# A change to a kernel

A Trainium2 kernel in raw Bass. Each change is traced through the code before it is run; then its result is given, and at the end why.

## The inputs

From the reference program:

~~~python
kernel_name = 'mk_xattn_seq_d1_seqx_r4_9cd3ae'
~~~

The reference program's inputs, by name, type and shape:

~~~text
x: float32 [8, 256, 512]
ctx_2048: float32 [8, 256, 512]
mask_BxS2_bf1: bool [8, 256]
L0_xattn_ln1_w: float32 [512]
L0_xattn_ln1_b: float32 [512]
L0_xattn_q_w: float32 [512, 512]
L0_xattn_q_b: float32 [512]
L0_xattn_k_w: float32 [512, 512]
L0_xattn_k_b: float32 [512]
L0_xattn_v_w: float32 [512, 512]
L0_xattn_v_b: float32 [512]
L0_xattn_cproj_w: float32 [512, 512]
L0_xattn_cproj_b: float32 [512]
L0_xattn_ln2_w: float32 [512]
L0_xattn_ln2_b: float32 [512]
L0_xattn_fc_w: float32 [512, 2048]
L0_xattn_fc_b: float32 [2048]
L0_xattn_proj_w: float32 [2048, 512]
L0_xattn_proj_b: float32 [512]
~~~

## The kernel

This version passes the check below. Parts that the changes do not touch are left out, as marked.

~~~python
import concourse.bass as bass
from concourse import mybir
from contextlib import ExitStack
fp32 = mybir.dt.float32
fp32r = mybir.dt.float32r
bf16 = mybir.dt.bfloat16
fp16 = mybir.dt.float16
u8 = mybir.dt.uint8
ALU = mybir.AluOpType
ACT = mybir.ActivationFunctionType
AX = mybir.AxisListType
def xattn_kernel(nc, x, ctx_in, mask, ln1_w, ln1_b, q_w, q_b, k_w, k_b, v_w, v_b, c_w, c_b,
                 ln2_w, ln2_b, fc_w, fc_b, proj_w, proj_b, out):
    B, LQ, D = x.shape
    LK = ctx_in.shape[1]
    H, HD = 16, 32
    INNER = fc_w.shape[1]
    P = 128
    KT = D // P
    TT = LQ // P
    KC = LK // P
    GH = P // HD
    NG = H // GH
    GROUPS = B * NG
    FT = INNER // P
    CH = 4
    CW = CH * P
    CHUNKS = B * LQ // CW
    VW = 1 + 3 * HD
    VW_LO = 1 + 2 * HD
    SCALE = float(HD) ** -0.5
    EPS = 1e-5
    PSHIFT = 7.5
    MASKED = float(2.0 ** 127)
    MAXROWS = 3 * HD + 1
    SUBROWS = 3 * HD + 3
    SCALE32 = float(mybir_f32(SCALE))
    ctx = ExitStack()
    with ctx:
        def sb(name, shape, dt, offset):
            return nc.alloc_sbuf_tensor_at(name, shape, dt, offset=offset)
        BASE = 16512
        KB = 1024
# ... lines 44 to 46 left out
        cols = sb("cols", [P, 6 * KT + FT], fp32, C0 + 512)
        maskcol = sb("maskcol", [P, B * KC], fp32, C0 + 704)
# ... lines 49 to 54 left out
        maskbias = sb("maskbias", [P, KC], fp32, C0 + 992)
# ... lines 56 to 63 left out
        att_t = sb("att_t", [P, 2, KT, LQ], fp32r, A2)
        p32 = sb("p32", [P, 2, 2 * LQ], fp32, A2 + 8 * KB)
        p_hi = sb("p_hi", [P, 8, 2 * LQ], fp16, A2 + 12 * KB)
        p_lo = sb("p_lo", [P, 8, 2 * LQ], fp16, A2 + 20 * KB)
        vparts = sb("vparts", [P, KC, H, VW], bf16, A2 + 28 * KB)
        A3 = R0 + 131 * KB
        xs = sb("xs", [P, 2, KT, LQ], fp32r, A3)
        cs = sb("cs", [P, 2, KT, LK], fp32r, A3 + 8 * KB)
        ctx_sb = sb("ctx_sb", [P, KC, D], fp32, A3 + 16 * KB)
        xn = sb("xn", [P, TT, D], fp32, A3 + 20 * KB)
        x_t = sb("x_t", [P, KT, LQ], fp32, A3 + 20 * KB)
        qk = sb("qk", [P, 4, LQ], fp32r, A3 + 24 * KB)
        v32 = sb("v32", [P, KC, D], fp32, A3 + 28 * KB)
        A4 = A3 + 32 * KB
        att = sb("att", [P, TT, D], fp32, A4)
        vb_bc = sb("vb_bc", [P, D], fp32, A4 + 4 * KB)
        cb_bc = sb("cb_bc", [P, D], fp32, A4 + 6 * KB)
        A5 = A4 + 8 * KB
        negm = sb("negm", [P, TT, GH], fp32, A5)
        m12 = sb("m12", [P, TT, 3 * GH], fp32r, A5 + 32)
        rl = sb("rl", [P, TT, H], fp32, A5 + 160)
        mrow = sb("mrow", [3 * GH, LQ], fp32r, A5 + 288)
        mrow_raw = sb("maskrow_raw", [B, LK], u8, A5 + 288 + KB)
        maskrow = sb("maskrow", [B, 2, LK], fp32, A5 + 544 + KB)
# ... lines 88 to 98 left out
        mask_rows = nc.dram_tensor("mask_rows", [B, 2, LK], fp32, kind="Internal").ap()
        qk_rows = nc.dram_tensor("qk_rows", [2, HD, GH, 4, LQ], fp32, kind="Internal").ap()
        LN1W, LN1B, QB, KB_, LN2W, LN2B, FCB = [KT * i for i in range(7)]
        psum = ctx.enter_context(nc.psum_tensor("psum", [P, 8, 512], fp32))
        ST, MX, PV, MS = 0, 2, 4, 6
        ACC, FC, TR = (0, 1, 6, 7), 2, 4
        def turned(c, t):
            return psum[:, (FC if isinstance(c, int) and c == 0 else TR) + t % 2, :]
        names = """x_loaded ctx_loaded ln1_loaded qkb_loaded small_loaded mlp_columns_loaded mask_stored out_stored
            ident_zero ident_ready pool_consts zeros_ready mask_ready maskbias_ready
            wq_loaded wk_loaded wv_loaded wc_loaded w_hi_qk w_hi_act w_lo_dve w_lo_pool
            qk_proj x_tr ctx_tr max_mm st_mm pv_mm m_tr att_tr v_proj c_proj
            x_affine qk_hi_done qk_lo_done p_hi_done p_lo_done mrow_ready att_hi_done att_lo_done
            v_cast v_rest v_split v_added max_taken m_hi_done m_lo_done pv_taken att_normed hidden_added
            ln_stats ln_mv ln_var ln_rstd x_normed cb_added x_hi_done x_lo_done ctx_hi_done ctx_lo_done
            qk_stored stack_filled0 stack_filled1 m_stored
            w2_hi w2_lo fc_mm proj_mm y_tr y_affine y_normed y_hi_done y_lo_done h_done h_hi_done h_lo_done
            pb_loaded pb_added out_added y_stats y_mv y_var y_rstd""".split()
        s = {n: ctx.enter_context(nc.semaphore(n)) for n in names}
        w2_loaded = [ctx.enter_context(nc.semaphore(f"w2_loaded{i}")) for i in range(FT)]
        stack_filled = [s["stack_filled0"], s["stack_filled1"]]
        SMALL = 4 * 16
        FILLS = (3 + 1) * 16
        def wait(eng, sem, value):
            if not isinstance(value, int) or value > 0:
                eng.wait_ge(s[sem] if isinstance(sem, str) else sem, value)
        def batch(b):
            return not isinstance(b, int) or 0 <= b < B
        def group(G):
            return not isinstance(G, int) or 0 <= G < GROUPS
        USES = [("qk", 0), ("ctx", 0), ("ctx", 1), ("m", 0), ("c", 1),
                ("qk", 1), ("m", 1), ("att", 0), ("att", 1), ("v", 0),
                ("qk", 2), ("m", 2), ("v", 1),
                ("qk", 3), ("m", 3), ("x", 0), ("x", 1), ("c", 0)]
        def emptied(it, kind, n):
            if kind in ("qk", "m"):
                G = it * NG + n + (3 if kind == "qk" else 1)
                if not group(G):
                    return None
                return ("qk_lo_done", (G + 1) * 2) if kind == "qk" else ("mrow_ready", G + 1)
            b = it + {"v": 1, "att": -1, "c": -1 - n, "x": 2, "ctx": 1}[kind]
            if not batch(b):
                return None
            return {"v": ("v_added", b * 2 + (n + 1)), "att": ("att_lo_done", b * 2 + (n + 1)),
                    "c": ("hidden_added", b * 2 + (n + 1)), "x": ("x_affine", b * 4 + 2 * (n + 1)),
                    "ctx": ("ctx_lo_done", b * 2 + (n + 1))}[kind]
        def bank_of(it, kind, n):
            k = USES.index((kind, n))
            for back in range(k - 2, k - 2 - 2 * len(USES), -2):
                before = emptied(it + back // len(USES), *USES[back % len(USES)])
                if before:
                    wait(nc.tensor, *before)
                    break
            return psum[:, MS + k % 2, :]
        def in_bank(kind, n):
            return psum[:, MS + USES.index((kind, n)) % 2, :]
        def iterations(eng, step, weights=None, tail=None):
            for g in range(2, NG):
                step(-2, g)
            step(-1, 0)
            if weights:
                weights()
            for g in range(1, NG):
                step(-1, g)
            for it in (0, 1):
                for g in range(NG):
                    step(it, g)
            with eng.Fori(2, B - 2) as it:
                for g in range(NG):
                    step(it, g)
            for it in (B - 2, B - 1, B):
                for g in range(NG):
                    step(it, g)
                    if tail and it >= B - 1:
                        tail(it, g)
            step(B + 1, 0)
        def chunks(eng, body):
            body(0, True)
            with eng.Fori(1, CHUNKS - 1) as c:
                body(c, False)
            body(CHUNKS - 1, False)
        def has_next(c):
            return not isinstance(c, int) or c < CHUNKS - 1
        def hidden_tile(j):
            if isinstance(j, int):
                return hidden[:, j, :]
            return hidden[:, bass.ds(j, 1), :].rearrange("p o d -> p (o d)")
        def fills_upto(G, parity):
            if isinstance(G, int):
                return (G // 2 + 1) * FILLS if G >= 0 else 0
            return (G - parity) * (FILLS // 2) + FILLS
        block = ctx.enter_context(nc.Block())
        @block.sync
        def _(sp):
            def address_follows():
                sp.wait_ge(s["pool_consts"], 1)
            def load_x(b):
                if not isinstance(b, int) or b > 0:
                    wait(sp, "x_loaded", b * 16)
                    address_follows()
                sp.dma_start(hidden[:, bass.ds(b * TT, TT), :] if not isinstance(b, int) else hidden[:, b * TT:(b + 1) * TT, :],
                             x_rows(x, b)).then_inc(s["x_loaded"], 16)
            def load_ctx(b):
                if not isinstance(b, int) or b > 0:
                    wait(sp, "ctx_tr", b * 2)
                    address_follows()
                sp.dma_start(ctx_sb[:, :, :], x_rows(ctx_in, b)).then_inc(s["ctx_loaded"], 16)
            def x_rows(src, b):
                rows = src[b:b + 1] if isinstance(b, int) else src[bass.ds(b, 1)]
                return rows.rearrange("o (t p) d -> p (o t) d", p=P)
# ... lines 209 to 217 left out
            def step(it, g):
                G = it * NG + g + 3
                b = it if g == 0 else it + 1
                if g == 0 and batch(it + 2) and not (isinstance(it, int) and it == -1):
                    load_x(it + 2)
                if g == 1 and batch(it + 2):
                    load_ctx(it + 2)
                if group(G):
                    scratch_rows = qk_rows[(g + 3) % 2]
                    filled = stack_filled[(g + 3) % 2]
                    wait(sp, filled, fills_upto(G - 2, (g + 3) % 2))
                    address_follows()
                    wait(sp, "qk_lo_done", (G + 1) * 2)
                    sp.dma_start(scratch_rows.rearrange("d h n q -> h d n q"), qk[:, :, :].bitcast(fp32)).then_inc(s["qk_stored"], 16)
                if group(G - 2):
                    slot = slice(GH * ((g + 1) % NG), GH * ((g + 1) % NG) + GH)
                    address_follows()
                    wait(sp, "mrow_ready", G - 1)
                    sp.dma_start(qst[3 * HD:3 * HD + 3, slot, :].bitcast(fp32),
                                 mrow[:, :].bitcast(fp32)).then_inc(s["m_stored"], 16)
                if group(G):
                    slot = slice(GH * ((g + 3) % NG), GH * ((g + 3) % NG) + GH)
                    row = mask_rows[b:b + 1] if isinstance(b, int) else mask_rows[bass.ds(b, 1)]
                    sp.dma_start(stacks[3 * HD:3 * HD + 1, slot, :, :].bitcast(fp32),
                                 row.rearrange("b (o n) q -> b o n q", o=1).to_broadcast([1, GH, 2, LK])).then_inc(filled, 16)
                    address_follows()
                    wait(sp, "qk_stored", (G + 1) * 16)
                    for r, parts in enumerate((slice(1, 3), slice(1, 4, 2), slice(0, 3, 2))):
                        sp.dma_start(stacks[HD * r:HD * r + HD, slot, :, :].bitcast(fp32),
                                     scratch_rows[:, :, parts, :]).then_inc(filled, 16)
            def load_tile(i):
                sp.dma_start(w_mlp_raw[i][:, 1, :].rearrange("p (k f) -> p k f", k=KT),
                             fc_w[:, i * P:(i + 1) * P].rearrange("(k p) f -> p k f", p=P)).then_inc(w2_loaded[i], 16)
                sp.dma_start(w_mlp_raw[i][:, 3, :], proj_w[i * P:(i + 1) * P, :]).then_inc(w2_loaded[i], 16)
            def tail(it, g):
                if it == B - 1 and g == 0:
                    wait(sp, "qk_proj", GROUPS)
                    wait(sp, "v_proj", B * 2)
                if it == B - 1 and g < 3:
                    load_tile(2 * g)
                    load_tile(2 * g + 1)
            iterations(sp, step, tail=tail)
            wait(sp, "c_proj", B * 2)
            sp.dma_start(pb_bc[:, :], proj_b.rearrange("(o n) -> o n", o=1).to_broadcast([P, D])).then_inc(s["pb_loaded"], 16)
            for i in range(6, FT):
                load_tile(i)
            def store(c, first):
                for t in range(CH):
                    wait(sp, "out_added", c * CH + (t + 1))
                    address_follows()
                    rows = out_rows(c * CH + t)
                    src = hidden[:, c * CH + t, :] if isinstance(c, int) else hidden[:, bass.ds(c * CH + t, 1), :].rearrange("p o d -> p (o d)")
                    sp.dma_start(rows, src).then_inc(s["out_stored"], 16)
            def out_rows(j):
                flat = out.rearrange("b (t p) d -> (b t) p d", p=P)
                return flat[j] if isinstance(j, int) else flat[bass.ds(j, 1)].rearrange("o p d -> (o p) d")
# ... lines 274 to 276 left out
        def _(pool):
            def small(dst, src, sem):
                with nc.allow_non_contiguous_dma(reason="per-partition vectors, a few KB"):
                    pool.dma_start(dst, src).then_inc(s[sem], 16)
            def column(v):
                return v.rearrange("(k p) -> p k", p=P)
            def repeated(v):
                return v.rearrange("(o n) -> o n", o=1).to_broadcast([P, D])
# ... lines 285 to 295 left out
            def inverse_std(b, n, var_sem, out_sem):
                wait(pool, var_sem, b + 1)
                pool.tensor_tensor(rstd[:, 0:n], vareps[:, 0:n], mhalf[:, 0:n], ALU.pow).then_inc(s[out_sem], 1)
# ... lines 299 to 312 left out
            def split_weight_lo(n):
                pool.wait_ge(s["w_hi_act"], n - 1)
                pool.tensor_tensor(w_att[:, n, 1, :, :], w_att_raw[:, n, 1, :, :], w_att[:, n, 0, :, :].bitcast(fp32),
                                   ALU.subtract).then_inc(s["w_lo_pool"], 1)
            def step(it, g):
                G = it * NG + g
                for u in range(4):
                    if u == 2 and g == 2 and batch(it + 2):
                        inverse_std(it + 2, TT, "ln_var", "ln_rstd")
                    if u == 2 and g == 0 and batch(it - 1):
                        b = it - 1
                        wait(pool, "pv_taken", (b + 1) * 16)
                        for t in range(TT):
                            a = att[:, t, :].rearrange("p (h d) -> p h d", h=H)
                            pool.tensor_tensor(a, a, rl[:, t, :].rearrange("p (h o) -> p h o", o=1).to_broadcast([P, H, HD]),
                                               ALU.mult).then_inc(s["att_normed"], 1)
                    if group(G):
                        wait(pool, "p_hi_done", (G * 4) + (u + 1))
                        wait(pool, "pv_mm", (G - 1) * 2)
                        slot = (g % 2) * 4 + u
                        pool.tensor_tensor(p_lo[:, slot, :], p32[:, u % 2, :], p_hi[:, slot, :],
                                           ALU.subtract).then_inc(s["p_lo_done"], 1)
                if g == 1 and batch(it + 1):
                    b = it + 1
                    wait(pool, "x_normed", (b + 1) * 2)
                    wait(pool, "small_loaded", SMALL)
                    for t in range(TT):
                        h = hidden_tile(b * TT + t)
                        pool.tensor_tensor(h, h, cb_bc[:, :], ALU.add).then_inc(s["cb_added"], 1)
            def ln2(j):
                inverse_std(j, 1, "y_var", "y_rstd")
            def tail(it, g):
                if it == B - 1:
                    ln2(g)
            iterations(pool, step, constants, tail)
            def pb(j):
                wait(pool, "y_normed", j + 1)
                h = hidden_tile(j)
                pool.tensor_tensor(h, h, pb_bc[:, :], ALU.add).then_inc(s["pb_added"], 1)
# ... lines 352 to 354 left out
            def body(c, first):
                if has_next(c):
                    for t in range(CH):
                        ln2(c * CH + (CH + t))
                        pb(c * CH + (CH + t))
            chunks(pool, body)
        @block.scalar
        def _(act):
            def weights():
                act.wait_ge(s["wq_loaded"], 16)
                act.wait_ge(s["wk_loaded"], 16)
                for c in range(NG):
                    for n in range(2):
                        act.activation(w_att[:, n, 0, :, c * P:(c + 1) * P], w_att_raw[:, n, 1, :, c * P:(c + 1) * P],
                                       ACT.Copy).then_inc(s["w_hi_qk"], 1)
                for n, sem in ((2, "wv_loaded"), (3, "wc_loaded")):
                    act.wait_ge(s[sem], 16)
                    act.activation(w_att[:, n, 0, :, :], w_att_raw[:, n, 1, :, :], ACT.Copy).then_inc(s["w_hi_act"], 1)
                act.wait_ge(s["qkb_loaded"], 32)
                act.wait_ge(s["mask_ready"], 3)
                act.activation(maskbias[:, :], maskcol[:, 0:KC], ACT.Copy).then_inc(s["maskbias_ready"], 1)
            def exps(it, g, u):
                G = it * NG + g
                if not group(G):
                    return
                kc = u % KC
                n = G * 4 + u
                wait(act, "st_mm", n + 1)
                wait(act, "p_lo_done", n - 1)
                act.activation(p32[:, u % 2, :], psum[:, ST + kc, :], ACT.Exp, bias=maskbias[:, kc:kc + 1], scale=SCALE32)
                wait(act, "pv_mm", (G - 1) * 2)
                act.activation(p_hi[:, (g % 2) * 4 + u, :], psum[:, ST + kc, :], ACT.Exp, bias=maskbias[:, kc:kc + 1],
                               scale=SCALE32).then_inc(s["p_hi_done"], 1)
            def context_hi(it, j):
                b = it + 1
                wait(act, "ctx_tr", b * 2 + (j + 1))
                act.activation(cs[:, 0, 2 * j:2 * j + 2, :], in_bank("ctx", j).rearrange("p (k q) -> p k q", k=2),
                               ACT.Copy).then_inc(s["ctx_hi_done"], 1)
            def values_cast(b, part):
                wait(act, "v_added", (b + 1) * 2)
                wait(act, "pv_mm", b * 8)
                if part:
                    wait(act, "v_rest", b + 1)
                lo = 1 + HD * part
                act.activation(vparts[:, :, :, lo:lo + HD], v32[:, :, :].rearrange("p c (h d) -> p c h d", h=H),
                               ACT.Copy).then_inc(s["v_cast"], 1)
            def step(it, g):
                if g == 0 and batch(it):
                    wait(act, "maskbias_ready", it + 1)
                G = it * NG + g + 3
                if group(G):
                    wait(act, "qk_proj", G + 1)
                    wait(act, "qk_stored", G * 16)
                    for n, col in ((0, QB), (1, KB_)):
                        act.activation(qk[:, 1 + n, :], in_bank("qk", g)[:, n * LQ:(n + 1) * LQ], ACT.Identity,
                                       bias=cols[:, col + (g + 3) % NG:col + (g + 3) % NG + 1]).then_inc(s["qk_hi_done"], 1)
                if g == 0 and batch(it + 1):
                    context_hi(it, 0)
                exps(it, g, 0)
                if g == 0 and batch(it + 1):
                    context_hi(it, 1)
                if g == 0:
                    exps(it, g, 1)
                if group(G - 2):
                    wait(act, "m_tr", G - 1)
                    wait(act, "m_stored", (G - 2) * 16)
                    act.activation(mrow[:, :], in_bank("m", g)[0:3 * GH, 0:LQ], ACT.Copy).then_inc(s["mrow_ready"], 1)
                if g == 0 and batch(it + 1):
                    wait(act, "x_affine", (it + 2) * 4)
                    act.activation(xs[:, 0, :, :], x_t[:, :, :], ACT.Copy).then_inc(s["x_hi_done"], 1)
                if g > 0:
                    exps(it, g, 1)
                if g == 0 and batch(it):
                    values_cast(it, 0)
                if g == 1 and batch(it - 1):
                    b = it - 1
                    wait(act, "c_proj", b * 2)
                    for j in range(2):
                        wait(act, "att_tr", b * 2 + (j + 1))
                        act.activation(att_t[:, 0, 2 * j:2 * j + 2, :], in_bank("att", j).rearrange("p (k q) -> p k q", k=2),
                                       ACT.Copy).then_inc(s["att_hi_done"], 1)
                if g == 3 and batch(it + 2):
                    b = it + 2
                    if isinstance(it, int) and it == -2:
                        act.wait_ge(s["ln1_loaded"], 32)
                    wait(act, "x_tr", (b + 1) * 2)
                    wait(act, "x_hi_done", b)
                    wait(act, "x_lo_done", b)
                    for k in range(KT):
                        act.activation(x_t[:, k, :], in_bank("x", k // 2)[:, (k % 2) * LQ:(k % 2 + 1) * LQ], ACT.Identity,
                                       scale=cols[:, LN1W + k:LN1W + k + 1],
                                       bias=cols[:, LN1B + k:LN1B + k + 1]).then_inc(s["x_affine"], 1)
                exps(it, g, 2)
                exps(it, g, 3)
                if g == 0 and batch(it):
                    values_cast(it, 1)
                if g == 3 and batch(it + 1) and not (isinstance(it, int) and it == -1):
                    b = it + 1
                    wait(act, "p_hi_done", b * 16)
                    cut = slice(b * KC, (b + 1) * KC) if isinstance(it, int) else bass.ds(b * KC, KC)
                    act.activation(maskbias[:, :], maskcol[:, cut], ACT.Copy).then_inc(s["maskbias_ready"], 1)
            def affine(c, j, t):
                wait(act, "y_tr", j + 1)
                wait(act, "y_lo_done", (j - t))
                for k in range(KT):
                    act.activation(y_t[:, k, t * P:(t + 1) * P], turned(c, t)[:, k * P:(k + 1) * P], ACT.Identity,
                                   scale=cols[:, LN2W + k:LN2W + k + 1],
                                   bias=cols[:, LN2B + k:LN2B + k + 1]).then_inc(s["y_affine"], 1)
            def gelu(F, f):
                wait(act, "fc_mm", F + 1)
                wait(act, "h_lo_done", F - 1)
                act.activation(h32[:, f % 2, :], psum[:, FC + f % 2, :], ACT.Gelu_apprx_tanh,
                               bias=cols[:, FCB + f:FCB + f + 1]).then_inc(s["h_done"], 1)
            def tail(it, g):
                if it == B - 1 and g == 2:
                    act.wait_ge(s["mlp_columns_loaded"], 3 * 16)
                    wait(act, "x_lo_done", B)
                    wait(act, "qk_stored", GROUPS * 16)
                    affine(0, 0, 0)
                if it == B - 1 and g == 3:
                    affine(0, 1, 1)
                    affine(0, 2, 2)
                if it == B and g == 0:
                    affine(0, 3, 3)
                if it == B and g == 1:
                    wait(act, "v_split", B)
                    gelu(0, 0)
            iterations(act, step, weights, tail)
            def body(c, first):
                for i in range(FT):
# ... lines 485 to 493 left out
        def _(dve):
            def weights_lo():
# ... lines 496 to 505 left out
                dve.tensor_scalar(maskrow[:, 1, :], mrow_raw[:, :], MASKED, -MASKED, ALU.mult, ALU.add).then_inc(s["mask_ready"], 1)
                dve.tensor_scalar(maskcol[:, :], maskcol_raw[:, :], SCALE32 * MASKED, -SCALE32 * MASKED,
                                  ALU.mult, ALU.add).then_inc(s["mask_ready"], 1)
                dve.wait_ge(s["mask_ready"], 2)
                dve.tensor_scalar_add(maskcol[:, :], maskcol[:, :], PSHIFT).then_inc(s["mask_ready"], 1)
            def maximum(it, g, heads):
                G = it * NG + g + 2
                if not group(G):
                    return
                if heads[0] == 0:
                    wait(dve, "m_lo_done", G)
                for h in heads:
                    n = G * 4 + h
                    wait(dve, "max_mm", n + 1)
                    dve.tensor_reduce(out=negm[:, :, h:h + 1], in_=psum[:, MX + h % 2, :].rearrange("p (t k) -> p t k", t=TT),
                                      axis=AX.X, op=ALU.max, negate=True).then_inc(s["max_taken"], 1)
                if heads[-1] == GH - 1:
                    wait(dve, "max_taken", (G + 1) * 4)
                    wait(dve, "m_tr", G)
                    dve.tensor_copy(m12[:, :, GH:2 * GH], negm[:, :, :]).then_inc(s["m_hi_done"], 1)
                    wait(dve, "m_hi_done", G + 1)
                    dve.tensor_tensor(m12[:, :, 2 * GH:3 * GH], negm[:, :, :], m12[:, :, GH:2 * GH].bitcast(fp32),
                                      ALU.subtract).then_inc(s["m_lo_done"], 1)
# ... lines 529 to 538 left out
            def add_hidden(it, t):
                b = it - 1 - t
                wait(dve, "c_proj", b * 2 + (t + 1))
                wait(dve, "cb_added", (b + 1) * 2)
                h = hidden_tile(b * TT + t)
                dve.tensor_tensor(h, in_bank("c", t), h, ALU.add).then_inc(s["hidden_added"], 1)
            def add_values(it, t):
                b = it + 1
                wait(dve, "v_proj", b * 2 + (t + 1))
                wait(dve, "v_split", b)
                dve.tensor_tensor(v32[:, t, :], in_bank("v", t), vb_bc[:, :], ALU.add).then_inc(s["v_added"], 1)
            def low_parts(it, g):
                G = it * NG + g + 3
                if group(G):
                    wait(dve, "qk_hi_done", (G + 1) * 2)
                    for n, col in ((0, QB), (1, KB_)):
                        piece = slice(n * LQ, (n + 1) * LQ)
                        dve.scalar_tensor_tensor(out=qk[:, 3 * n, :], in0=in_bank("qk", g)[:, piece],
                                                 scalar=cols[:, col + (g + 3) % NG:col + (g + 3) % NG + 1],
                                                 in1=qk[:, 1 + n, :].bitcast(fp32), op0=ALU.add,
                                                 op1=ALU.subtract).then_inc(s["qk_lo_done"], 1)
            v_heads = v32[:, :, :].rearrange("p c (h d) -> p c h d", h=H)
            def context_lo(it, j):
                b = it + 1
                wait(dve, "ctx_hi_done", b * 2 + (j + 1))
                dve.tensor_tensor(cs[:, 1, 2 * j:2 * j + 2, :], in_bank("ctx", j).rearrange("p (k q) -> p k q", k=2),
                                  cs[:, 0, 2 * j:2 * j + 2, :].bitcast(fp32), ALU.subtract).then_inc(s["ctx_lo_done"], 1)
            def products_out(it, g):
                G = it * NG + g - 1
                if not group(G):
                    return
                if (g - 1) % NG == 0:
                    wait(dve, "att_tr", it * 2)
                for t in range(TT):
                    wait(dve, "pv_mm", G * 2 + (t + 1))
                    rows = psum[:, PV + t, 0:GH * VW].rearrange("p (h c) -> p h c", c=VW)
                    h0 = GH * ((g - 1) % NG)
                    dve.tensor_reduce(out=att[:, t, h0 * HD:(h0 + GH) * HD].rearrange("p (h d) -> p h d", h=GH),
                                      in_=rows[:, :, 1:VW].rearrange("p h (s d) -> p h d s", s=3),
                                      axis=AX.X, op=ALU.add).then_inc(s["pv_taken"], 1)
                    dve.reciprocal(rl[:, t, h0:h0 + GH], rows[:, :, 0]).then_inc(s["pv_taken"], 1)
            def step(it, g):
                if isinstance(it, int) and it == B and g == 0:
                    ln2_norm(CH - 1, CH - 1)
                low_parts(it, g)
                if g == 0 and batch(it + 1):
                    context_lo(it, 0)
                    context_lo(it, 1)
                if g == 3 and batch(it + 2):
                    b = it + 2
                    wait(dve, "ln_rstd", b + 1)
                    wait(dve, "x_tr", b * 2)
                    wait(dve, "x_hi_done", b)
                    wait(dve, "x_lo_done", b)
                    for t in range(TT):
                        dve.tensor_scalar(xn[:, t, :], hidden_tile(b * TT + t), mv[:, t, 0:1], rstd[:, t:t + 1],
                                          ALU.subtract, ALU.mult).then_inc(s["x_normed"], 1)
                products_out(it, g)
                maximum(it, g, (0, 1))
                if g == 0 and batch(it + 1):
                    wait(dve, "x_hi_done", it + 2)
                    dve.tensor_tensor(xs[:, 1, :, :], x_t[:, :, :], xs[:, 0, :, :].bitcast(fp32),
                                      ALU.subtract).then_inc(s["x_lo_done"], 1)
                if g == 0 and batch(it):
                    wait(dve, "v_cast", it * 2 + 1)
                    for kc in range(KC):
                        ins = dve.tensor_tensor(v_heads[:, kc], v_heads[:, kc], vparts[:, kc, :, 1:1 + HD], ALU.subtract)
                    ins.then_inc(s["v_rest"], 1)
                if g == 1 and batch(it - 1):
                    b = it - 1
                    for j in range(2):
                        wait(dve, "att_hi_done", b * 2 + (j + 1))
                        dve.tensor_tensor(att_t[:, 1, 2 * j:2 * j + 2, :], in_bank("att", j).rearrange("p (k q) -> p k q", k=2),
                                          att_t[:, 0, 2 * j:2 * j + 2, :].bitcast(fp32), ALU.subtract).then_inc(s["att_lo_done"], 1)
                if g == 2 and batch(it + 2):
                    b = it + 2
                    wait(dve, "x_loaded", (b + 1) * 16)
                    wait(dve, "ln_rstd", b)
                    wait(dve, "x_normed", b * 2)
                    statistics(b, [b * TT + t for t in range(TT)], "ln_stats", "ln_mv", "ln_var")
                if g in (1, 2) and batch(it + 1):
                    add_values(it, g - 1)
                if g == 0 and batch(it - 2):
                    add_hidden(it, 1)
                if g == 3 and batch(it - 1):
                    add_hidden(it, 0)
                maximum(it, g, (2, 3))
                if g == 0 and batch(it):
                    wait(dve, "v_cast", it * 2 + 2)
                    for kc in range(KC):
                        ins = dve.tensor_tensor(vparts[:, kc, :, 1 + 2 * HD:VW], v_heads[:, kc],
                                                vparts[:, kc, :, 1 + HD:1 + 2 * HD], ALU.subtract)
                    ins.then_inc(s["v_split"], 1)
            def weights(i):
                dve.wait_ge(w2_loaded[i], 32)
                dve.tensor_copy(w_mlp[i][:, 0::2, :], w_mlp_raw[i][:, 1::2, :]).then_inc(s["w2_hi"], 1)
                dve.wait_ge(s["w2_hi"], i + 1)
                dve.tensor_tensor(w_mlp[i][:, 1::2, :], w_mlp_raw[i][:, 1::2, :], w_mlp[i][:, 0::2, :].bitcast(fp32),
                                  ALU.subtract).then_inc(s["w2_lo"], 1)
            def ln2_stats(j):
                wait(dve, "y_rstd", j)
                wait(dve, "y_normed", j)
                statistics(j, [j], "y_stats", "y_mv", "y_var")
            def ln2_norm(j, t):
                wait(dve, "y_rstd", j + 1)
                wait(dve, "y_tr", j - 1)
                dve.tensor_scalar(yn[:, t % 2, :], hidden_tile(j), mv[:, 0, 0:1], rstd[:, 0:1],
                                  ALU.subtract, ALU.mult).then_inc(s["y_normed"], 1)
            def split_y(c):
                wait(dve, "y_affine", (c + 1) * CH * KT)
                wait(dve, "fc_mm", c * FT)
                for k in range(KT):
                    dve.tensor_copy(y_hi[:, k, :], y_t[:, k, :]).then_inc(s["y_hi_done"], 1)
                    wait(dve, "y_hi_done", c * KT + (k + 1))
                    dve.tensor_tensor(y_lo[:, k, :], y_t[:, k, :], y_hi[:, k, :].bitcast(fp32),
                                      ALU.subtract).then_inc(s["y_lo_done"], 1)
            def split_h(F, f):
                wait(dve, "h_done", F + 1)
                wait(dve, "proj_mm", F - 1)
                dve.tensor_copy(h_hi[:, f % 2, :], h32[:, f % 2, :]).then_inc(s["h_hi_done"], 1)
                wait(dve, "h_hi_done", F + 1)
                dve.tensor_tensor(h_lo[:, f % 2, :], h32[:, f % 2, :], h_hi[:, f % 2, :].bitcast(fp32),
                                  ALU.subtract).then_inc(s["h_lo_done"], 1)
            def tail(it, g):
                if it == B - 1:
                    if g == 0:
                        wait(dve, "hidden_added", CH)
                        wait(dve, "ln_rstd", B)
                        wait(dve, "x_normed", B * 2)
                    else:
                        ln2_norm(g - 1, g - 1)
                    ln2_stats(g)
# ... lines 671 to 674 left out
                if it == B and g == 1:
                    weights(2)
                    wait(dve, "att_tr", B * 2)
                    split_h(0, 0)
                    weights(3)
            iterations(dve, step, weights_lo, tail)
            def add_out(c):
                wait(dve, "proj_mm", (c + 1) * FT)
                for t in range(CH):
                    wait(dve, "pb_added", c * CH + (t + 1))
                    h = hidden_tile(c * CH + t)
                    dve.tensor_tensor(h, psum[:, ACC[t], :], h, ALU.add).then_inc(s["out_added"], 1)
# ... lines 687 to 707 left out
        def _(pe):
            def three_passes(out_ap, pairs, last_sem=None):
                n = len(pairs)
                for i, (a_hi, a_lo, b_hi, b_lo) in enumerate(pairs):
                    nc.tensor.matmul(out_ap, a_hi, b_hi, start=(i == 0), stop=False)
                    nc.tensor.matmul(out_ap, a_hi, b_lo, start=False, stop=False)
                    ins = nc.tensor.matmul(out_ap, a_lo, b_hi, start=False, stop=(i == n - 1))
                return ins
            pe.wait_ge(s["ident_ready"], 1)
            def transposed_scores(it, g, pair):
                G = it * NG + g
                if not group(G):
                    return
                if pair == 0:
                    wait(pe, "m_stored", (G + 1) * 16)
                for kc in range(KC):
                    n = G * 4 + 2 * pair + kc
                    wait(pe, "p_hi_done", n - 1)
                    for hh in range(2):
                        h = GH * g + 2 * pair + hh
                        ins = nc.tensor.matmul(psum[:, ST + kc, hh * LQ:(hh + 1) * LQ],
                                               kst[0:SUBROWS, h, kc * P:(kc + 1) * P], qst[0:SUBROWS, h, :],
                                               start=True, stop=True)
                    ins.then_inc(s["st_mm"], 1)
            def scores(it, g, heads):
                G = it * NG + g + 2
                if not group(G):
                    return
                if heads[0] == 0:
                    wait(pe, stack_filled[g % 2], fills_upto(G, g % 2))
                    wait(pe, "pool_consts", 5)
                for hh in heads:
                    h = GH * ((g + 2) % NG) + hh
                    wait(pe, "max_taken", G * 4 + (hh - 1))
                    for t in range(TT):
                        ins = nc.tensor.matmul(psum[:, MX + hh % 2, t * LK:(t + 1) * LK],
                                               qst[0:MAXROWS, h, t * P:(t + 1) * P], kst[0:MAXROWS, h, :],
                                               start=True, stop=True)
                    ins.then_inc(s["max_mm"], 1)
            def project_qk(it, g):
                G = it * NG + g + 3
# ... lines 749 to 751 left out
                wait(pe, "ctx_lo_done", (b + 1) * 2)
                wait(pe, "x_lo_done", b + 1)
                if isinstance(it, int) and it == -1:
                    pe.wait_ge(s["w_lo_dve"], 2 * G + 2)
# ... lines 756 to 763 left out
                ins.then_inc(s["qk_proj"], 1)
            def project_v(it, t):
                if not batch(it + 1):
                    return
                wait(pe, "w_lo_dve", 2 * NG + 1)
                bank = bank_of(it, "v", t)
                three_passes(bank, [(cs[:, 0, k, t * P:(t + 1) * P], cs[:, 1, k, t * P:(t + 1) * P],
                                     w_att[:, 2, 0, k, :], w_att[:, 2, 1, k, :]) for k in range(KT)]).then_inc(s["v_proj"], 1)
            def project_c(it, t):
                b = it - 1 - t
                if not batch(b):
                    return
                wait(pe, "att_lo_done", (b + 1) * 2)
                wait(pe, "w_lo_pool", 1)
                bank = bank_of(it, "c", t)
                three_passes(bank, [(att_t[:, 0, k, t * P:(t + 1) * P], att_t[:, 1, k, t * P:(t + 1) * P],
                                     w_att[:, 3, 0, k, :], w_att[:, 3, 1, k, :]) for k in range(KT)]).then_inc(s["c_proj"], 1)
            def transposes(it, kind, j, b, src, ready, per_batch, done):
                if not batch(b):
                    return
                wait(pe, ready, (b + 1) * per_batch)
                bank = bank_of(it, kind, j)
                for i in range(2):
                    for t in range(TT):
                        k = 2 * j + i
                        ins = nc.tensor.transpose(bank[:, i * LQ + t * P:i * LQ + (t + 1) * P],
                                                  src[:, t, k * P:(k + 1) * P], ident[:, :])
                ins.then_inc(s[done], 1)
            def values(it, g):
                G = it * NG + g - 1
                if not group(G):
                    return
                b = it - 1 if g == 0 else it
                wait(pe, "p_lo_done", (G + 1) * 4)
                wait(pe, "v_split", b + 1)
                gp = (g - 1) % NG
                for t in range(TT):
                    wait(pe, "pv_taken", (G - 1) * 4 + (2 * t + 2))
                    for hh in range(GH):
                        o = psum[:, PV + t, hh * VW:(hh + 1) * VW]
                        for kc in range(KC):
                            slot = (gp % 2) * 4 + (hh // 2) * 2 + kc
                            cut = slice((hh % 2) * LQ + t * P, (hh % 2) * LQ + (t + 1) * P)
                            nc.tensor.matmul(o, p_hi[:, slot, cut], vparts[:, kc, GH * gp + hh, :],
                                             start=(kc == 0), stop=False)
                            ins = nc.tensor.matmul(o[:, 0:VW_LO], p_lo[:, slot, cut], vparts[:, kc, GH * gp + hh, 0:VW_LO],
                                                   start=False, stop=(kc == KC - 1))
                    ins.then_inc(s["pv_mm"], 1)
            def transpose_max(it, g):
                G = it * NG + g + 1
                if not group(G):
                    return
                wait(pe, "m_lo_done", G + 1)
                bank = bank_of(it, "m", g)
                for t in range(TT):
                    ins = nc.tensor.transpose(bank[0:3 * GH, t * P:(t + 1) * P], m12[:, t, :].bitcast(fp32), ident[:, :])
                ins.then_inc(s["m_tr"], 1)
            def step(it, g):
                if isinstance(it, int) and it == B and g == 0:
                    transpose_y(0, CH - 1, CH - 1)
                project_qk(it, g)
                transposed_scores(it, g, 0)
                if g == 0:
                    transposes(it, "ctx", 0, it + 1, ctx_sb, "ctx_loaded", 16, "ctx_tr")
                    values(it, g)
                    transposes(it, "ctx", 1, it + 1, ctx_sb, "ctx_loaded", 16, "ctx_tr")
                    scores(it, g, (0, 1))
                    transpose_max(it, g)
                else:
                    transpose_max(it, g)
                    values(it, g)
                    if g == 1:
                        for j in range(2):
                            transposes(it, "att", j, it - 1, att, "att_normed", 2, "att_tr")
                    scores(it, g, (0, 1))
                if g == 3:
                    for j in range(2):
                        transposes(it, "x", j, it + 2, xn, "x_normed", 2, "x_tr")
                transposed_scores(it, g, 1)
                if g == 0:
                    project_c(it, 1)
                if g == 1:
                    project_v(it, 0)
                if g == 2:
                    project_v(it, 1)
                if g == 3:
                    project_c(it, 0)
                scores(it, g, (2, 3))
            def fc(c, F, f):
                wait(pe, "w2_lo", f + 1)
                wait(pe, "h_done", F - 1)
                for k in range(KT):
                    wait(pe, "y_lo_done", c * KT + (k + 1))
                    w = w_mlp[f][:, :, k * P:(k + 1) * P]
                    bank = psum[:, FC + f % 2, :]
                    nc.tensor.matmul(bank, w[:, 0, :], y_hi[:, k, :], start=(k == 0), stop=False)
                    nc.tensor.matmul(bank, w[:, 0, :], y_lo[:, k, :], start=False, stop=False)
                    ins = nc.tensor.matmul(bank, w[:, 1, :], y_hi[:, k, :], start=False, stop=(k == KT - 1))
                ins.then_inc(s["fc_mm"], 1)
            def proj(c, F, f):
                wait(pe, "h_lo_done", F + 1)
                if isinstance(F, int) and F == 0:
                    wait(pe, "p_hi_done", GROUPS * 4)
                    wait(pe, "hidden_added", B * 2)
                for t in range(CH):
                    if f == 0:
                        wait(pe, "out_added", (c - 1) * CH + (t + 1))
                    cut = slice(t * P, (t + 1) * P)
                    acc = psum[:, ACC[t], :]
                    nc.tensor.matmul(acc, h_hi[:, f % 2, cut], w_mlp[f][:, 2, :], start=(f == 0), stop=False)
                    nc.tensor.matmul(acc, h_hi[:, f % 2, cut], w_mlp[f][:, 3, :], start=False, stop=False)
                    ins = nc.tensor.matmul(acc, h_lo[:, f % 2, cut], w_mlp[f][:, 2, :], start=False, stop=(f == FT - 1))
                ins.then_inc(s["proj_mm"], 1)
            def transpose_y(c, j, t):
                wait(pe, "y_normed", j + 1)
                wait(pe, "y_affine", (j - 1) * KT)
                for k in range(KT):
                    ins = nc.tensor.transpose(turned(c, t)[:, k * P:(k + 1) * P], yn[:, t % 2, k * P:(k + 1) * P], ident[:, :])
                ins.then_inc(s["y_tr"], 1)
            def tail(it, g):
# ... lines 884 to 889 left out
                if it == B and g == 1:
                    fc(0, 0, 0)
            iterations(pe, step, tail=tail)
            def body(c, first):
                for i in range(FT):
# ... lines 895 to 903 left out
def mybir_f32(v):
    import numpy as np
    return np.float32(v)
_INS = ["x", "ctx_2048", "mask_BxS2_bf1"] + ["L0_xattn_" + n for n in (
    "ln1_w", "ln1_b", "q_w", "q_b", "k_w", "k_b", "v_w", "v_b", "cproj_w", "cproj_b",
    "ln2_w", "ln2_b", "fc_w", "fc_b", "proj_w", "proj_b")]
_OUTS = [((8, 256, 512), "float32")]
def kernel(**inputs):
# ... lines 912 to 917 left out
    for name in _INS:
# ... lines 919 to 922 left out
        args.append(nc.dram_tensor(f"in_{name}_dram", a.shape, _mybir.dt.from_np(a.dtype), kind="ExternalInput").ap())
    for i, (shape, dtype) in enumerate(_OUTS):
        dt = _mybir.dt.from_np(_np.dtype(dtype))
        args.append(nc.dram_tensor(f"out_{i}_dram", shape, dt, kind="ExternalOutput").ap())
# ... lines 927 to 931 left out
~~~

## The check

Each version is built for the chip and then run in the instruction-level simulator with its race detector on. The run must end, and the outputs must be finite and agree with the reference within bounds. A version can fail by a data race, a semaphore race, a deadlock, NaN or inf, wrong values, a read of memory that it has not written, or a refusal by the build. The simulator fills memory that was never written with NaN and refuses most reads of bytes that still belong to an earlier tile.

## Change 1, to the kernel above

~~~diff
--- before.py
+++ after.py
@@ -129,7 +129,7 @@
         USES = [("qk", 0), ("ctx", 0), ("ctx", 1), ("m", 0), ("c", 1),
                 ("qk", 1), ("m", 1), ("att", 0), ("att", 1), ("v", 0),
                 ("qk", 2), ("m", 2), ("v", 1),
-                ("qk", 3), ("m", 3), ("x", 0), ("x", 1), ("c", 0)]
+                ("qk", 3), ("m", 3), ("c", 0), ("x", 0), ("x", 1)]
         def emptied(it, kind, n):
             if kind in ("qk", "m"):
                 G = it * NG + n + (3 if kind == "qk" else 1)
@@ -415,6 +415,13 @@
                     context_hi(it, 1)
                 if g == 0:
                     exps(it, g, 1)
+                if g == 1 and batch(it - 1):
+                    b = it - 1
+                    wait(act, "c_proj", b * 2)
+                    for j in range(2):
+                        wait(act, "att_tr", b * 2 + (j + 1))
+                        act.activation(att_t[:, 0, 2 * j:2 * j + 2, :], in_bank("att", j).rearrange("p (k q) -> p k q", k=2),
+                                       ACT.Copy).then_inc(s["att_hi_done"], 1)
                 if group(G - 2):
                     wait(act, "m_tr", G - 1)
                     wait(act, "m_stored", (G - 2) * 16)
@@ -426,13 +433,6 @@
                     exps(it, g, 1)
                 if g == 0 and batch(it):
                     values_cast(it, 0)
-                if g == 1 and batch(it - 1):
-                    b = it - 1
-                    wait(act, "c_proj", b * 2)
-                    for j in range(2):
-                        wait(act, "att_tr", b * 2 + (j + 1))
-                        act.activation(att_t[:, 0, 2 * j:2 * j + 2, :], in_bank("att", j).rearrange("p (k q) -> p k q", k=2),
-                                       ACT.Copy).then_inc(s["att_hi_done"], 1)
                 if g == 3 and batch(it + 2):
                     b = it + 2
                     if isinstance(it, int) and it == -2:
@@ -593,7 +593,8 @@
                     for t in range(TT):
                         dve.tensor_scalar(xn[:, t, :], hidden_tile(b * TT + t), mv[:, t, 0:1], rstd[:, t:t + 1],
                                           ALU.subtract, ALU.mult).then_inc(s["x_normed"], 1)
-                products_out(it, g)
+                if g != 1:
+                    products_out(it, g)
                 maximum(it, g, (0, 1))
                 if g == 0 and batch(it + 1):
                     wait(dve, "x_hi_done", it + 2)
@@ -610,6 +611,8 @@
                         wait(dve, "att_hi_done", b * 2 + (j + 1))
                         dve.tensor_tensor(att_t[:, 1, 2 * j:2 * j + 2, :], in_bank("att", j).rearrange("p (k q) -> p k q", k=2),
                                           att_t[:, 0, 2 * j:2 * j + 2, :].bitcast(fp32), ALU.subtract).then_inc(s["att_lo_done"], 1)
+                if g == 1:
+                    products_out(it, g)
                 if g == 2 and batch(it + 2):
                     b = it + 2
                     wait(dve, "x_loaded", (b + 1) * 16)
@@ -829,25 +832,28 @@
                     transposes(it, "ctx", 1, it + 1, ctx_sb, "ctx_loaded", 16, "ctx_tr")
                     scores(it, g, (0, 1))
                     transpose_max(it, g)
-                else:
+                    project_c(it, 1)
+                if g == 1:
+                    transpose_max(it, g)
+                    scores(it, g, (0, 1))
+                    for j in range(2):
+                        transposes(it, "att", j, it - 1, att, "att_normed", 2, "att_tr")
+                    values(it, g)
+                    project_v(it, 0)
+                if g == 2:
                     transpose_max(it, g)
                     values(it, g)
-                    if g == 1:
-                        for j in range(2):
-                            transposes(it, "att", j, it - 1, att, "att_normed", 2, "att_tr")
                     scores(it, g, (0, 1))
-                if g == 3:
-                    for j in range(2):
-                        transposes(it, "x", j, it + 2, xn, "x_normed", 2, "x_tr")
-                transposed_scores(it, g, 1)
-                if g == 0:
-                    project_c(it, 1)
-                if g == 1:
-                    project_v(it, 0)
-                if g == 2:
                     project_v(it, 1)
                 if g == 3:
+                    transpose_max(it, g)
+                    values(it, g)
+                    scores(it, g, (0, 1))
                     project_c(it, 0)
+                    transposes(it, "x", 0, it + 2, xn, "x_normed", 2, "x_tr")
+                transposed_scores(it, g, 1)
+                if g == 3:
+                    transposes(it, "x", 1, it + 2, xn, "x_normed", 2, "x_tr")
                 scores(it, g, (2, 3))
             def fc(c, F, f):
                 wait(pe, "w2_lo", f + 1)
~~~

### Trace

1. The hunks, in order.
 - `USES`: `("c", 0)` moves ahead of `("x", 0)` and `("x", 1)`. Bank `MS + k % 2` becomes c0 k=15 → bank 7, x0 k=16 → bank 6, x1 k=17 → bank 7. The predecessors that `bank_of` waits on change with it.
 - ACT, g==1: the `att_hi` block (waits `c_proj`, `att_tr`; reads banks of `att` 0/1; writes `att_t[:, 0]`; increments `att_hi_done`) now precedes the `mrow` copy (waits `m_tr`, `m_stored`; increments `mrow_ready`) and `exps(it, g, 1)`.
 - DVE: at g==1 `products_out` moves behind `maximum(it, g, (0, 1))` and the `att_lo` subtraction. It touches `PV` banks 4 and 5, `att`, `rl` and `pv_taken`.
 - PE `step`: the per-g order is rewritten. At g0 c1 precedes the second `transposed_scores`; at g1 the order is m1, scores, att0, att1, values, v0; at g3 c0, x0, `transposed_scores` pair 1, x1.

2. Constants. HD=32 gives GH=4; H=16 gives NG=4; the output shape gives B=8, LQ=256, D=512, so KT=4 and TT=2. GROUPS=32. No shape or allocation changes, so no space sum is needed.

3. Does PE still use banks 6 and 7 in `USES` order? The new issue order is g0: qk0, ctx0, ctx1, m0, c1; g1: qk1, m1, att0, att1, v0; g2: qk2, m2, v1; g3: qk3, m3, c0, x0, x1. The list indices run 0,1,2,3,4 / 5,6,7,8,9 / 10,11,12 / 13,14,15,16,17, the same order. Every use therefore waits on the real previous user of its bank. This closes on `for back in range(k - 2, ...)`.

4. First trips, it=-2, g=3: only the x transposes for batch 0 have work. x0 looks back to m3 with `G = it * NG + n + 1` = -4, not a group; x1 looks back to c0 with b=-3, not a batch. The walk goes on to earlier entries that are also absent, so there is no wait. ACT waits `x_tr` ≥ 2 before `x_affine`, and PE issues both transposes. At it=-1, qk0 looks back to x0: `x_affine` ≥ 2, which ACT reaches. This closes.

5. x1 now sits after `transposed_scores(it, 3, 1)`. Can that cycle with ACT, whose `wait(act, "x_tr", (b + 1) * 2)` needs x1? Pair 1 waits `p_hi_done` ≥ G*4+1 and G*4+2, that is `exps` 0 and 1 of this group. On ACT both precede the x block at g==3, so no cycle. x1 itself waits `hidden_added` for c0; DVE's `add_hidden(it, 0)` needs `c_proj`, issued earlier on PE, and DVE's preceding `maximum(it, g, (0, 1))` needs scores that are also issued earlier. `xn` and `x_t` share offset A3 + 20 KB, but `x_affine` waits for both transposes. This closes.

6. c1 earlier at g0: its bank 6 predecessor is ctx1, `ctx_lo_done` ≥ (it+1)*2+2. DVE's `context_lo(it, 1)` needs `context_hi(it, 1)`, behind `exps(it, 0, 0)` on ACT, which needs only pair 0 of the scores, issued before. This closes.

7. DVE at g1: `maximum` now comes before `products_out`, and PE issues `scores(it, g, (0, 1))` before `values`. At it=0, g=1, PE's `values` has G=0 and waits `p_lo_done` ≥ 4 and `pv_taken` ≥ a negative number (skipped); DVE then waits `pv_mm` 1 and 2. The orders agree. `batch(it - 1)` is false there, so the `att` blocks do not run in this trip.

8. The moved ACT block. On it=1, g=1, `batch(0)` is true for the first time. ACT's order in this step is: qk hi; `exps(1, 1, 0)`; then the block with `wait(act, "att_tr", b * 2 + (j + 1))`, b=0: `att_tr` ≥ 1, then `att_tr` ≥ 2; only afterwards `act.activation(mrow[:, :], in_bank("m", g)...).then_inc(s["mrow_ready"], 1)`. Which PE instruction raises `att_tr` to 2, and what does it wait for?

9. PE at it=1, g=1: qk1, `transposed_scores` pair 0, `transpose_max` (m1, bank 6), scores, att0, att1.
 - att0 is k=7, bank 7. Its predecessor is k=5, qk1, with G = 4+1+3 = 8: `qk_lo_done` ≥ 18. DVE's `low_parts(1, 1)` is first in its step, and ACT's qk hi precedes the moved block. `att_normed` ≥ 2 comes from Pool in step (1, 0). So att0 can issue, `att_tr` reaches 1, and ACT passes j=0.
 - att1 is k=8, bank 6. Its predecessor is k=6, `("m", 1)`: G = `it * NG + n + 1` = 4+1+1 = 6, so `emptied` returns `("mrow_ready", 7)`. PE waits `mrow_ready` ≥ 7 before att1.

10. How many `mrow_ready` increments can exist by then? ACT makes one per step with `group(G - 2)`, where G-2 = it*4+g+1. The first is group 0 at it=-1, g=3. Step (1, 0) gives group 5, so the count is 6. The seventh belongs to group 6 in step (1, 1), and it now stands behind `wait(act, "att_tr", 2)`. ACT is the only incrementer among the printed engine lines, and `mrow_ready` is by name this copy's signal.
 ACT waits for att1 on PE; PE's att1 waits for the `mrow` copy on ACT. The Trainium skill's PSUM page says the ScalarE queue is strict FIFO, so the copy cannot overtake the blocked activation. PE's permitted reordering, as the TensorE page states it, pulls only weight loads ahead; matmuls stay in program order, and the wait itself is issued before att1.

11. Can another value free it? Before the change the copy of m1 preceded the `att_tr` waits on ACT, so `mrow_ready` 7 came first. Now no other instruction drains m1: DVE does not touch `in_bank("m", ...)`, and SP's `mrow` store only waits on `mrow_ready`. The cycle is closed on every schedule. `iterations` emits it=1 statically in `for it in (0, 1)`, before the `Fori`.

12. Remaining places. The deferred `products_out` at g1 writes `att` only after `att_tr` ≥ it*2 in the g==1 case, where `(g - 1) % NG == 0`, so the earlier transposes are finished. c0's `att_lo_done` comes from g1. project_qk, tail and body are partly left out; none of the printed lines makes them a substitute source of `mrow_ready`.

13. Weighing. Steps 3 to 7 found nothing that fails earlier, and no new operand is illegal. The certain fault is the two-engine cycle at it=1, g=1: ACT at `att_tr` ≥ 2, PE at `mrow_ready` ≥ 7. SP, DVE and Pool then stall behind them. The forecast is that the run will stop without finishing, before any wrong value could be compared.

Verdict before the run: it deadlocks (chance of passing: 2 in 100).

### Result

The version deadlocked.

~~~text
DeadlockException: Deadlock detected!
simulate(): machine quiescent with 15 timeline(s) still parked — deadlock:
  Core 0: PE waits for ACT, ACT waits for PE.
  The program has branches, so an instruction said to be still to come may never run.
  Core 0: PE is stuck at I-4426 (Matmult, kernel.py:792): mrow_ready (Sem137) is 6 and must be >= 7. ACT I-1339 (Activation, kernel.py:428) would add 1, but comes 2 instructions after I-1336, where ACT is stuck; 13 more instructions would add to it.
  Core 0: ACT is stuck at I-1336 (Activation, kernel.py:423): att_tr (Sem129) is 1 and must be >= 2. PE I-4429 (Matmult, kernel.py:792) would add 1, but comes 3 instructions after I-4426, where PE is stuck; 8 more instructions would add to it.
  Core 0: PL is stuck at I-726 (EventSemaphore, just before kernel.py:333): p_hi_done (Sem135) is 21 and must be >= 22. ACT I-1344 (Activation, kernel.py:
~~~

## Trying a fix

Steps 8 to 11 found this fault: PE stuck at `mrow_ready` 6 of 7 before att1, ACT stuck at `att_tr` 1 of 2 before its `mrow` copy. A repair can put that copy first; the block may still precede `exps(it, g, 1)`.

~~~diff
--- before.py
+++ after.py
@@ -416,4 +416,8 @@
                 if g == 0:
                     exps(it, g, 1)
+                if group(G - 2):
+                    wait(act, "m_tr", G - 1)
+                    wait(act, "m_stored", (G - 2) * 16)
+                    act.activation(mrow[:, :], in_bank("m", g)[0:3 * GH, 0:LQ], ACT.Copy).then_inc(s["mrow_ready"], 1)
                 if g == 1 and batch(it - 1):
                     b = it - 1
@@ -423,8 +427,4 @@
                         act.activation(att_t[:, 0, 2 * j:2 * j + 2, :], in_bank("att", j).rearrange("p (k q) -> p k q", k=2),
                                        ACT.Copy).then_inc(s["att_hi_done"], 1)
-                if group(G - 2):
-                    wait(act, "m_tr", G - 1)
-                    wait(act, "m_stored", (G - 2) * 16)
-                    act.activation(mrow[:, :], in_bank("m", g)[0:3 * GH, 0:LQ], ACT.Copy).then_inc(s["mrow_ready"], 1)
                 if g == 0 and batch(it + 1):
                     wait(act, "x_affine", (it + 2) * 4)
~~~

The `mrow` copy needs only `m_tr`, raised before att1 on PE, and the previous `m_stored`; so `mrow_ready` reaches 7 and att1 can issue. The block still precedes `exps(it, g, 1)`, but att0 and att1 wait for nothing that this activation produces. The rest of the new order, such as x1 behind c0's `hidden_added`, runs past it=1 for the first time; its waits point to earlier work. A hidden fault in left-out lines is the remaining, smaller risk. Chance of passing: 88 in 100.

The patched version passed the check.

The run confirms that the one moved block cures the deadlock and that the rest of the reordering passes beside it, though no run tested those hunks alone; the patched version was not run on a chip. It adds no wait. It gives up one part of the change: the attention copy ahead of the `mrow` copy, so att0's copy again stands behind `m_tr` and `m_stored`. It stays ahead of `exps(it, g, 1)`.

## Why change 1 failed

`bank_of` and `emptied` decide the case: a copy that frees a bank must stand, on its engine, before every wait that needs the bank's next use. Before the change PE also issued m1 before att1, but ACT's `mrow` copy preceded the attention block.

A chip would hang too (not run): the Trainium skill's page on hangs names unsatisfiable semaphore waits as a cause, and its PSUM page makes the ScalarE queue strict FIFO.

The trace in hindsight. Steps 8 to 10 decided it, and their numbers hold.

Step 4 is false in "At it=-1, qk0 looks back to x0": qk0 there has G = -4+0+3 = -1, not a group. The first bank 6 user of that trip is ctx1, whose search passes the absent qk0 and reaches x0, with `x_affine` ≥ 2.

Step 7 is false in "`pv_taken` ≥ a negative number" for t=1: -4+4 = 0, skipped all the same; t=0 gives -2.

Step 6 is false in "which needs only pair 0 of the scores": `exps` also waits on `p_lo_done` and `pv_mm`, both met from earlier steps, so its conclusion stands.

Part of the body of `project_qk` is left out, so step 9 takes its bank use from `USES`; the message agrees that PE reached att1. The doubt about unseen increments of `mrow_ready` in step 12 is settled: the message names an ACT instruction as the next to add, and its 13 more are exactly the `mrow` copies that ACT's printed code still has after that one.

The patched version ran to the end, which agrees with steps 5 to 7 that the other moves close no cycle.

To carry over. When a consumer engine's copies out of shared PSUM banks are reordered, list the producer's issue order per bank and check that each copy which frees a bank precedes, on its engine, every wait for a later use of that bank.
